# Last batch's epilogue split into 128-row tiles: attention output, projection, layer norms and FFN pipelined per tile across all engines

A Trainium2 kernel in raw Bass, reviewed for correctness before it was run.

## The reference

~~~python
import numpy as np
import jax
import jax.numpy as jnp
def _softmax(x, axis=-1):
    return jax.nn.softmax(x, axis=axis)
def _gelu(x):
    return jax.nn.gelu(x, approximate=True)
def _silu(x):
    return jax.nn.silu(x)
def _sigmoid(x):
    return jax.nn.sigmoid(x)
def _layernorm(x, axis=-1, eps=1e-05):
    m = jnp.mean(x, axis=axis, keepdims=True)
    v = jnp.var(x, axis=axis, keepdims=True)
    return (x - m) / jnp.sqrt(v + eps)
def _scatter_add(tgt, idx, src, axis=0):
    return tgt.at[idx].add(src)
def _segment_sum(src, seg, n):
    return jax.ops.segment_sum(src, seg, n)
kernel_name = 'mk_xattn_ffn_d1_seqx_r8_1d4a5e'
def setup_inputs(seed: int=0):
    np.random.seed(seed)
    _w = jnp.asarray
    def _rec_inputs():
        import jax
        import jax.numpy as jnp
        _rk = jax.random.key(seed)
        x = -0.000125 + 0.9999 * jax.random.normal(jax.random.fold_in(_rk, 1), (4, 256, 128), jnp.float32)
        _lenS = 256 - jax.random.randint(jax.random.fold_in(_rk, 7), (4,), 0, max(1, 256 // 4) + 1, jnp.int32)
        _lenS2 = 512 - jax.random.randint(jax.random.fold_in(_rk, 8), (4,), 0, max(1, 512 // 4) + 1, jnp.int32)
        _ctx_768P = jax.random.normal(jax.random.fold_in(_rk, 11), (4, 16, 96), jnp.float32)
        _ctx_768c = jax.random.dirichlet(jax.random.fold_in(_rk, 511), 0.3 * jnp.ones((16,), jnp.float32), (4, 512))
        _ctx_768t = jnp.einsum('bsk,bkd->bsd', _ctx_768c, _ctx_768P)
        _ctx_768t = _ctx_768t * jax.lax.rsqrt(jnp.mean(jnp.square(_ctx_768t)) + 1e-12) * 0.953939
        ctx_768 = 0.00272024 + 0.999456 * (_ctx_768t + 0.3 * jax.random.normal(jax.random.fold_in(_rk, 611), (4, 512, 96), jnp.float32))
        return (x, ctx_768)
    x, ctx_768 = _rec_inputs()
    def _L0_xattn_setup():
        import jax, jax.numpy as jnp
        import numpy as np
        HEADS = 16
        DIM_HEAD = 64
        SCALE = DIM_HEAD ** (-0.5)
        QUERY_DIM = 128
        CONTEXT_DIM = 96
        INNER_DIM = HEADS * DIM_HEAD
        key = jax.random.key(seed)
        ks = jax.random.split(key, 7)
        B, Nq, Nk = (8, 512, 77)
        x = jax.random.normal(ks[0], (B, Nq, QUERY_DIM), dtype=jnp.float32)
        context = jax.random.normal(ks[1], (B, Nk, CONTEXT_DIM), dtype=jnp.float32)
        Wq = jax.random.normal(ks[2], (QUERY_DIM, INNER_DIM), dtype=jnp.float32) * QUERY_DIM ** (-0.5)
        Wk = jax.random.normal(ks[3], (CONTEXT_DIM, INNER_DIM), dtype=jnp.float32) * CONTEXT_DIM ** (-0.5)
        Wv = jax.random.normal(ks[4], (CONTEXT_DIM, INNER_DIM), dtype=jnp.float32) * CONTEXT_DIM ** (-0.5)
        Wo = jax.random.normal(ks[5], (INNER_DIM, QUERY_DIM), dtype=jnp.float32) * INNER_DIM ** (-0.5)
        bo = jnp.zeros((QUERY_DIM,), dtype=jnp.float32)
        return {'x': x, 'context': context, 'Wq': Wq, 'Wk': Wk, 'Wv': Wv, 'Wo': Wo, 'bo': bo}
    _L0_xattn_all = _L0_xattn_setup()
    _L0_xattn_in = {k: v for k, v in _L0_xattn_all.items() if k in ('Wq', 'Wk', 'Wv', 'Wo', 'bo')}
    del _L0_xattn_all
    def _L0_ffn_setup():
        import jax, jax.numpy as jnp
        import numpy as np
        B, S, D, F, E = (2, 256, 128, 512, 8)
        LN_EPS = 1e-05
        def _xavier(key, shape, fan_in, fan_out):
            a = np.sqrt(6.0 / (fan_in + fan_out))
            return jax.random.uniform(key, shape, jnp.float32, -a, a)
        key = jax.random.key(seed)
        ks = jax.random.split(key, 8)
        tgt = jax.random.normal(ks[0], (B, S, D), jnp.float32)
        router_w = _xavier(ks[1], (E, D), D, E)
        router_b = jnp.zeros((E,), jnp.float32)
        w1 = _xavier(ks[2], (E, D, F), D, F)
        b1 = jnp.zeros((E, F), jnp.float32)
        w2 = _xavier(ks[3], (E, F, D), F, D)
        b2 = jnp.zeros((E, D), jnp.float32)
        gamma = jnp.ones((D,), jnp.float32)
        beta = jnp.zeros((D,), jnp.float32)
        return {'tgt': tgt, 'router_w': router_w, 'router_b': router_b, 'w1': w1, 'b1': b1, 'w2': w2, 'b2': b2, 'gamma': gamma, 'beta': beta}
    _L0_ffn_all = _L0_ffn_setup()
    _L0_ffn_in = {k: v for k, v in _L0_ffn_all.items() if k in ('router_w', 'router_b', 'w1', 'b1', 'w2', 'b2', 'gamma', 'beta')}
    del _L0_ffn_all
    return {'x': x, 'ctx_768': ctx_768, 'L0_xattn_Wq': _L0_xattn_in['Wq'], 'L0_xattn_Wk': _L0_xattn_in['Wk'], 'L0_xattn_Wv': _L0_xattn_in['Wv'], 'L0_xattn_Wo': _L0_xattn_in['Wo'], 'L0_xattn_bo': _L0_xattn_in['bo'], 'L0_ffn_router_w': _L0_ffn_in['router_w'], 'L0_ffn_router_b': _L0_ffn_in['router_b'], 'L0_ffn_w1': _L0_ffn_in['w1'], 'L0_ffn_b1': _L0_ffn_in['b1'], 'L0_ffn_w2': _L0_ffn_in['w2'], 'L0_ffn_b2': _L0_ffn_in['b2'], 'L0_ffn_gamma': _L0_ffn_in['gamma'], 'L0_ffn_beta': _L0_ffn_in['beta']}
def reference(x, ctx_768, L0_xattn_Wq, L0_xattn_Wk, L0_xattn_Wv, L0_xattn_Wo, L0_xattn_bo, L0_ffn_router_w, L0_ffn_router_b, L0_ffn_w1, L0_ffn_b1, L0_ffn_w2, L0_ffn_b2, L0_ffn_gamma, L0_ffn_beta):
    import jax
    import jax.numpy as jnp
    def _L0_xattn_ref(x, context, Wq, Wk, Wv, Wo, bo):
        import jax, jax.numpy as jnp
        import numpy as np
        HEADS = 16
        DIM_HEAD = 64
        SCALE = DIM_HEAD ** (-0.5)
        QUERY_DIM = 128
        CONTEXT_DIM = 96
        INNER_DIM = HEADS * DIM_HEAD
        B, Nq, _ = x.shape
        Nk = context.shape[1]
        q = x @ Wq
        k = context @ Wk
        v = context @ Wv
        q = q.reshape(B, Nq, HEADS, DIM_HEAD).transpose(0, 2, 1, 3)
        k = k.reshape(B, Nk, HEADS, DIM_HEAD).transpose(0, 2, 1, 3)
        v = v.reshape(B, Nk, HEADS, DIM_HEAD).transpose(0, 2, 1, 3)
        sim = jnp.einsum('bhid,bhjd->bhij', q, k) * SCALE
        attn = jax.nn.softmax(sim, axis=-1)
        out = jnp.einsum('bhij,bhjd->bhid', attn, v)
        out = out.transpose(0, 2, 1, 3).reshape(B, Nq, INNER_DIM)
        return out @ Wo + bo
    def _L0_ffn_ref(tgt, router_w, router_b, w1, b1, w2, b2, gamma, beta):
        import jax, jax.numpy as jnp
        import numpy as np
        B, S, D, F, E = (2, 256, 128, 512, 8)
        LN_EPS = 1e-05
        def _xavier(key, shape, fan_in, fan_out):
            a = np.sqrt(6.0 / (fan_in + fan_out))
            return jax.random.uniform(key, shape, jnp.float32, -a, a)
        logits = jnp.einsum('bsd,ed->bse', tgt, router_w) + router_b
        rw = jax.nn.softmax(logits, axis=-1)
        rw = jnp.zeros_like(rw).at[..., 0].set(1.0)
        h = jax.nn.relu(jnp.einsum('bsd,edf->besf', tgt, w1) + b1[None, :, None, :])
        eo = jnp.einsum('besf,efd->besd', h, w2) + b2[None, :, None, :]
        tgt2 = jnp.einsum('besd,bse->bsd', eo, rw)
        x = tgt + tgt2
        mean = jnp.mean(x, axis=-1, keepdims=True)
        var = jnp.mean(jnp.square(x - mean), axis=-1, keepdims=True)
        return (x - mean) * jax.lax.rsqrt(var + LN_EPS) * gamma + beta
    x = x + _L0_xattn_ref(_layernorm(x, axis=-1), ctx_768, L0_xattn_Wq, L0_xattn_Wk, L0_xattn_Wv, L0_xattn_Wo, L0_xattn_bo)
    x = x + _L0_ffn_ref(_layernorm(x, axis=-1), L0_ffn_router_w, L0_ffn_router_b, L0_ffn_w1, L0_ffn_b1, L0_ffn_w2, L0_ffn_b2, L0_ffn_gamma, L0_ffn_beta)
    return x
_drawn_inputs = setup_inputs
def setup_inputs(seed=0):
    import zlib
    import numpy as np
    out = dict(_drawn_inputs(seed))
    spreads = {'L0_xattn_bo': (0.0, 0.1),
     'L0_ffn_router_b': (0.0, 0.1),
     'L0_ffn_b1': (0.0, 0.1),
     'L0_ffn_b2': (0.0, 0.1),
     'L0_ffn_gamma': (1.0, 0.2),
     'L0_ffn_beta': (0.0, 0.1)}
    factors = {}
    for name, (base, spread) in spreads.items():
        noise = np.random.default_rng([zlib.crc32(name.encode()), seed]).standard_normal(out[name].shape)
        drawn = base * np.exp(spread * noise) if base else spread * noise
        out[name] = jnp.asarray(drawn.astype(out[name].dtype))
    for name, factor in factors.items():
        out[name] = (out[name] * factor).astype(out[name].dtype)
    return out
~~~

## The kernel before

This version passed the check below.

Parts that the change does not touch are left out, as marked.

~~~python
from contextlib import ExitStack
import concourse.bass as bass
from concourse import mybir
ALU = mybir.AluOpType
ACT = mybir.ActivationFunctionType
F32 = mybir.dt.float32
F32R = mybir.dt.float32r
AX_X = mybir.AxisListType.X
EPS = 1e-5
def xattn_ffn_kernel(nc, x, ctxT, Wq, Wk, Wv, Wo, bo, w1, b1T, w2, b2, gamma, beta, out):
    P = 128
    N, D = x.shape
    C, NKB = ctxT.shape
    INNER = Wq.shape[1]
    DH = 64
    H = INNER // DH
    F = w1.shape[1]
    B = 4
    NQ, NK = N // B, NKB // B
    PAIRS = H // 2
    UNITS = B * PAIRS
    QT, KT, TT = NQ // P, NK // P, NQ // P
    NT = N // P
    FC = F // P
    LN_GROUPS = ((0, 2), (2, 8))
    XT_GROUPS = ((0, 2), (2, 6), (6, 8))
    HALF = INNER // 2
    SCALE = DH ** -0.5
    assert D == P and NK == 512 and QT == 2 and KT == 4 and FC == 4 and PAIRS == 8 and C <= P
    with ExitStack() as ctx:
        def sb(name, shape, dt=F32):
            return ctx.enter_context(nc.sbuf_tensor(name, shape, dt))
        def bank(name):
            return ctx.enter_context(nc.psum_tensor(name, [P, 512], F32))
        def sem(name):
            return ctx.enter_context(nc.semaphore(name))
# ... lines 37 to 74 left out
        credits = sb("credits", [P, 4])
        xbo = sb("xbo", [P, NT, D])
        x2 = sb("x2", [P, TT, D])
        x2b = sb("x2b", [P, TT, D])
        t_sb = sb("t_sb", [P, TT, D])
        tb2 = sb("tb2", [P, TT, D])
        tT = sb("tT", [D, NQ])
        hid = sb("hid", [P, FC, NQ])
        y_sb = sb("y_sb", [P, TT, D])
        yg = sb("yg", [P, TT, D])
        out_sb = sb("out_sb", [P, NT, D])
        score_bank = [bank(f"score_bank{i}") for i in range(2)]
        ptr_bank = bank("ptr_bank")
        pv_bank = bank("pv_bank")
        q_bank, k_bank = bank("q_bank"), bank("k_bank")
        v_bank = bank("v_bank")
        last_ptr = (ptr_bank, q_bank, k_bank, score_bank[0])
        tail_bank = (*score_bank, q_bank, k_bank)
        wo_bank = bank("wo_bank")
        ld_x0, ld_x1 = sem("ld_x0"), sem("ld_x1")
        ld_wq, ld_wk, ld_wv = ([sem(f"{w}{h}") for h in range(2)] for w in ("ld_wq", "ld_wk", "ld_wv"))
        ld_ctx0, ld_ctx1 = sem("ld_ctx0"), sem("ld_ctx1")
        ld_wo, ld_ffn, ld_rows = sem("ld_wo"), sem("ld_ffn"), sem("ld_rows")
        ld_cv = [sem("ld_cv0"), sem("ld_cv1")]
        consts_made = sem("consts_made")
        ctx_hi_made, ctx_lo_made = sem("ctx_hi_made"), sem("ctx_lo_made")
        ctx_rest = sem("ctx_rest")
        wk_hi_made, wk_lo_made = sem("wk_hi_made"), sem("wk_lo_made")
        wq_hi_made, wq_lo_made = sem("wq_hi_made"), sem("wq_lo_made")
        wv_hi_made, wv_lo_made = sem("wv_hi_made"), sem("wv_lo_made")
        w_rest = sem("w_rest")
        ln1_stats, ln1_aggr, ln1_eps, ln1_rstd = sem("ln1_stats"), sem("ln1_aggr"), sem("ln1_eps"), sem("ln1_rstd")
        xn_made, xT_done, xT_hi_made, xT_lo_made = sem("xn_made"), sem("xT_done"), sem("xT_hi_made"), sem("xT_lo_made")
        xbo_made = sem("xbo_made")
        q_done, q_hi_made, q_lo_made = sem("q_done"), sem("q_hi_made"), sem("q_lo_made")
        q_doubled = [sem("q_doubled0"), sem("q_doubled1")]
        k_done, k_hi_made, k_lo_made = sem("k_done"), sem("k_hi_made"), sem("k_lo_made")
        v_done, v_kept = sem("v_done"), sem("v_kept")
        scored, maxed, exped = sem("scored"), sem("maxed"), sem("exped")
        rden_made, normed, transposed = sem("rden_made"), sem("normed"), sem("transposed")
        ptr_kept = sem("ptr_kept")
        pv_done, attn_kept, wo_done = sem("pv_done"), sem("attn_kept"), sem("wo_done")
        ln2_stats, ln2_aggr, ln2_eps, ln2_rstd = (sem(s) for s in ("ln2_stats", "ln2_aggr", "ln2_eps", "ln2_rstd"))
        t_made, tb2_made = sem("t_made"), sem("tb2_made")
        ffn_done = sem("ffn_done")
        ffn_kept = sem("ffn_kept")
        y_made, ln3_stats, ln3_aggr, ln3_eps, ln3_rstd = (sem(s) for s in ("y_made", "ln3_stats", "ln3_aggr", "ln3_eps", "ln3_rstd"))
        wo_kept = sem("wo_kept")
        x2b_made, yg_made = sem("x2b_made"), sem("yg_made")
        out_made, stored = sem("out_made"), sem("stored")
        tail_hid = sem("tail_hid")
        tail_relu = [sem("tail_relu_act"), sem("tail_relu_dve")]
        def cols(b, n):
            return slice(b * n, b * n + n) if isinstance(b, int) else bass.ds(b * n, n)
        def after(b):
            return nc.s_assert_within(b + 1, 1, B - 1,
                                      skip_runtime_bounds_check_because="used only where b < B - 1")
        def before(b):
            return (b * (B - 1)) // B
        def when(eng, holds, cond, emit):
            if holds:
                emit()
            else:
                with eng.If(cond()):
                    emit()
        block = ctx.enter_context(nc.Block())
        @block.sync
        def _(sp):
# ... lines 143 to 153 left out
            def double_queries(u, par):
                sp.wait_ge(q_hi_made, u + 1)
                for h in range(2):
                    src, dst = slice(h * DH, h * DH + DH), slice(DH - h * DH, P - h * DH)
                    sp.dma_start(q_hh[dst, par, h, :].bitcast(F32), q_hh[src, par, h, :].bitcast(F32)).then_inc(q_doubled[par], 16)
            def move_context(half, bb):
                for dst, src in ((cv_hi[half], ctx_hi), (cv_lo[half], ctx_lo)):
                    sp.dma_start(dst[:, :].bitcast(F32), src[:, cols(bb, NK)].bitcast(F32)).then_inc(ld_cv[half], 16)
            sp.wait_ge(ctx_hi_made, 1)
            sp.wait_ge(ctx_lo_made, 1)
# ... lines 164 to 166 left out
            for k, row in enumerate((bo, b2, gamma, beta)):
                sp.dma_start(rows[:, k, :], row.partition_broadcast(P)).then_inc(ld_rows, 16)
            sp.dma_start(w1_sb[:, :], w1).then_inc(ld_ffn, 16)
            sp.dma_start(w2_sb[:, :, :], w2.rearrange("(c p) d -> p c d", p=P)).then_inc(ld_ffn, 16)
            sp.dma_start(b1_sb[:, :], b1T).then_inc(ld_ffn, 16)
            def store(fb):
                sp.dma_start(out[cols(fb, NQ), :].rearrange("(t p) d -> p t d", p=P),
                             out_sb[:, cols(fb, TT), :]).then_inc(stored, 16)
            with sp.Fori(0, B) as b:
                for p in range(PAIRS):
# ... lines 177 to 187 left out
                    if p == 1:
                        with sp.If(b > 1):
                            sp.wait_ge(out_made, before(b) * TT + 1)
                            store(before(before(b)))
            sp.wait_ge(out_made, (B - 1) * TT + 1)
            store(B - 2)
            for t in range((B - 1) * TT, NT):
                sp.wait_ge(out_made, t + 2)
                sp.dma_start(out[t * P:t * P + P, :], out_sb[:, t, :]).then_inc(stored, 16)
            sp.wait_ge(stored, 16 * (B - 1 + TT))
        @block.gpsimd
        def _(pool):
            nc.gpsimd.memset(ident[:, :], 0.0).then_inc(consts_made, 1)
            nc.gpsimd.memset(neghalf[:, :], -0.5).then_inc(consts_made, 1)
            nc.gpsimd.memset(eps[:, :], EPS).then_inc(consts_made, 1)
            pool.wait_ge(consts_made, 3)
            nc.gpsimd.affine_select(out=ident[:, :], in_=ident[:, :], compare_op=ALU.not_equal, fill=1.0,
                                    base=0, pattern=[[-1, P]], channel_multiplier=1).then_inc(consts_made, 1)
            def rstd1(g):
                tiles = slice(*LN_GROUPS[g])
                pool.wait_ge(ln1_aggr, tiles.stop)
                nc.gpsimd.tensor_tensor(ve1[:, tiles], mv1[:, tiles, 1], eps[:, tiles], ALU.add).then_inc(ln1_eps, 1)
                pool.wait_ge(ln1_eps, g + 1)
                nc.gpsimd.tensor_tensor(rs1[:, tiles], ve1[:, tiles], neghalf[:, tiles], ALU.pow).then_inc(ln1_rstd, 1)
            def split(hi, lo, full, s_made, base):
                nc.gpsimd.tensor_copy(hi, full).then_inc(s_made, 1)
                pool.wait_ge(s_made, base + 1)
                nc.gpsimd.tensor_tensor(lo, full, hi.bitcast(F32), ALU.subtract).then_inc(s_made, 1)
            rstd1(0)
            upper = slice(HALF, INNER)
            pool.wait_ge(ld_wv[1], 16)
            split(wv_hi[:, upper], wv_lo[:, upper], wv_sb[:, upper], w_rest, 0)
            pool.wait_ge(ld_wk[1], 16)
            split(wk_hi[:, upper], wk_lo[:, upper], wk_sb[:, upper], w_rest, 2)
            pool.wait_ge(ld_wq[1], 16)
            split(wq_hi[:, upper], wq_lo[:, upper], wq_sb[:, upper], w_rest, 4)
            rstd1(1)
            pool.wait_ge(ld_ctx1, 16)
            for b in range(1, B):
                c = cols(b, NK)
                split(ctx_hi[:, c], ctx_lo[:, c], ctx_sb[:, c], ctx_rest, 2 * b - 2)
            pool.wait_ge(ld_rows, 4 * 16)
            pool.wait_ge(ld_x0, 16)
            pool.wait_ge(ld_x1, 16)
            nc.gpsimd.tensor_tensor(xbo[:, :, :], x_sb[:, :, :],
                                    bo_b.unsqueeze(1).to_broadcast([P, NT, D]), ALU.add).then_inc(xbo_made, 1)
            def per_tile(row):
                return row.unsqueeze(1).to_broadcast([P, TT, D])
            with pool.Fori(0, B) as b:
                pool.wait_ge(ln2_aggr, b * TT + TT)
                nc.gpsimd.tensor_tensor(ve2[:, :], mv2[:, :, 1], eps[:, 0:TT], ALU.add).then_inc(ln2_eps, 1)
                pool.wait_ge(ln2_eps, b + 1)
                nc.gpsimd.tensor_tensor(rs2[:, :], ve2[:, :], neghalf[:, 0:TT], ALU.pow).then_inc(ln2_rstd, 1)
                nc.gpsimd.tensor_tensor(x2b[:, :, :], x2[:, :, :], per_tile(beta_b), ALU.add).then_inc(x2b_made, 1)
                pool.wait_ge(t_made, b * TT + TT)
                nc.gpsimd.tensor_tensor(tb2[:, :, :], t_sb[:, :, :], per_tile(b2_b), ALU.add).then_inc(tb2_made, 1)
                pool.wait_ge(ln3_aggr, b * TT + TT)
                nc.gpsimd.tensor_tensor(ve3[:, :], mv3[:, :, 1], eps[:, 0:TT], ALU.add).then_inc(ln3_eps, 1)
                pool.wait_ge(ln3_eps, b + 1)
                nc.gpsimd.tensor_tensor(rs3[:, :], ve3[:, :], neghalf[:, 0:TT], ALU.pow).then_inc(ln3_rstd, 1)
        @block.scalar
        def _(act):
            act.dma_start(ctx_sb[:, 0:NK], ctxT[:, 0:NK]).then_inc(ld_ctx0, 16)
            def keep_xT_hi(g, src):
                lo, hi = XT_GROUPS[g]
                act.wait_ge(xT_done, g + 1)
                nc.scalar.activation(xnT_hi[:, lo * P:hi * P], src[:, 0:(hi - lo) * P], ACT.Copy).then_inc(xT_hi_made, 1)
            def keep_q_hi(u, par, src=q_bank):
                act.wait_ge(q_done, u + 1)
                for h in range(2):
                    r = slice(h * DH, h * DH + DH)
                    ins = nc.scalar.activation(q_hh[r, par, h, :], src[r, 0:NQ], ACT.Copy, scale=SCALE)
                ins.then_inc(q_hi_made, 1)
            def keep_k_hi(u, par, src=k_bank):
                act.wait_ge(k_done, u + 1)
                for h in range(2):
                    r = slice(h * DH, h * DH + DH)
                    ins = nc.scalar.activation(k_hl[r, par, h, :], src[r, :], ACT.Copy)
                ins.then_inc(k_hi_made, 1)
            def keep_values(n, half, kt, src=v_bank):
                act.wait_ge(v_done, n + 1)
                nc.scalar.activation(values[:, kt, half * HALF:half * HALF + HALF], src[:, :],
                                     ACT.Copy).then_inc(v_kept, 1)
            def exp_tile(n, par, i):
                act.wait_ge(maxed, n + 1)
                nc.scalar.activation(probs[:, i, :], score_bank[i % 2][:, :], ACT.Exp, bias=negmax[:, par, i:i + 1],
                                     accum_out=den[:, par, i:i + 1]).then_inc(exped, 1)
            def keep_transposed(n, par, i, src=ptr_bank):
                h, qt = i // QT, i % QT
                act.wait_ge(transposed, n + 1)
                nc.scalar.activation(probsT[:, par, h, :, qt * P:qt * P + P],
                                     src[:, :].rearrange("k (t q) -> k t q", t=KT),
                                     ACT.Copy).then_inc(ptr_kept, 1)
            def keep_tT(fb):
                act.wait_ge(ffn_done, fb * 4 + 1)
                nc.scalar.activation(tT[:, :], v_bank[:, 0:NQ], ACT.Copy).then_inc(ffn_kept, 1)
            def keep_hidden(fb, k):
                act.wait_ge(ld_ffn, 3 * 16)
                act.wait_ge(ffn_done, fb * 4 + 2 + k)
                for j in range(2):
                    c = 2 * k + j
                    ins = nc.scalar.activation(hid[:, c, :], v_bank[:, j * NQ:j * NQ + NQ], ACT.Relu,
                                               bias=b1_sb[:, c:c + 1])
                ins.then_inc(ffn_kept, 1)
            def high_half(hi, full, s_loaded, s_made):
                act.wait_ge(s_loaded, 16)
                nc.scalar.activation(hi, full, ACT.Copy).then_inc(s_made, 1)
            high_half(ctx_hi[:, 0:NK], ctx_sb[:, 0:NK], ld_ctx0, ctx_hi_made)
            high_half(wk_hi[:, 0:HALF], wk_sb[:, 0:HALF], ld_wk[0], wk_hi_made)
# ... lines 297 to 300 left out
            keep_q_hi(0, 0)
            act.wait_ge(q_hi_made, 1)
            for h in range(2):
                r, across = slice(h * DH, h * DH + DH), slice(DH - h * DH, P - h * DH)
                ins = nc.scalar.activation(q_hh[across, 0, h, :], q_hh[r, 0, h, :].bitcast(F32), ACT.Copy)
            ins.then_inc(q_doubled[0], 32)
            keep_k_hi(1, 1, score_bank[1])
            keep_q_hi(1, 1, wo_bank)
# ... lines 309 to 316 left out
            with act.Fori(0, B) as b:
                def slot(p):
                    par, nxt = p % 2, (p + 1) % 2
                    n = b * (4 * PAIRS) + 4 * p
                    for i in range(4):
# ... lines 322 to 326 left out
                        if i == 1:
                            when(act, p < PAIRS - 2, lambda: b < B - 1,
                                 lambda: keep_k_hi(b * PAIRS + p + 2, par))
                            if p in (4, 5):
                                when(act, False, lambda: b < 1, lambda: keep_xT_hi(p - 3, v_bank))
                            if p == 3:
                                when(act, False, lambda: b > 0, lambda: keep_tT(before(b)))
                            if p in (4, 5):
                                when(act, False, lambda: b > 0, lambda: keep_hidden(before(b), p - 4))
                    when(act, p < 4, lambda: b < B - 1,
                         lambda: keep_values(b * 8 + 4 + p, 1 if p < 4 else 0, p % 4))
                for p in range(PAIRS):
                    when(act, p < PAIRS - 1, lambda: b < B - 1, lambda: slot(p))
            for i in range(4):
                keep_transposed(UNITS * 4 - 4 + i, 1, i, last_ptr[i])
            keep_tT(B - 1)
            for c in range(0, FC, 2):
                act.wait_ge(tail_hid, c + 1)
                nc.scalar.activation(hid[:, c, :], tail_bank[c][:, 0:NQ], ACT.Relu,
                                     bias=b1_sb[:, c:c + 1]).then_inc(tail_relu[0], 1)
        @block.vector
        def _(dve):
            def stats(st, mv, src, tiles, s_stats, s_aggr, base, carrier=None):
                for k, t in enumerate(tiles):
                    nc.vector.bn_stats(st[:, t, :], src[:, t, :]).then_inc(s_stats, 1)
                for k, t in enumerate(tiles):
                    if isinstance(base, int):
                        dve.wait_ge(s_stats, base + k + 1)
                    elif k == 0:
                        dve.wait_ge(s_stats, base + len(tiles))
                        nc.vector.memset(carrier[:, :], 0.0)
                    nc.vector.bn_aggr(mv[:, t, :], st[:, t, :]).then_inc(s_aggr, 1)
            def apply_norm(dst, src, mv, rs, t, s_made):
                nc.vector.tensor_scalar(dst[:, t, :], src[:, t, :], mv[:, t, 0:1], rs[:, t:t + 1],
                                        ALU.subtract, ALU.mult).then_inc(s_made, 1)
            def low_half(lo, full, hi, s_made):
                nc.vector.tensor_tensor(lo, full, hi.bitcast(F32), ALU.subtract).then_inc(s_made, 1)
            def keep_xT_lo(g, src):
                lo, hi = XT_GROUPS[g]
                dve.wait_ge(xT_hi_made, g + 1)
                low_half(xnT_lo[:, lo * P:hi * P], src[:, 0:(hi - lo) * P], xnT_hi[:, lo * P:hi * P], xT_lo_made)
            def keep_q_lo(u, par, src=q_bank):
                dve.wait_ge(q_hi_made, u + 1)
                for h in range(2):
                    r = slice(h * DH, h * DH + DH)
                    ins = nc.vector.scalar_tensor_tensor(out=q_lo[r, par, :], in0=src[r, 0:NQ], scalar=SCALE,
                                                         in1=q_hh[r, par, h, :].bitcast(F32),
                                                         op0=ALU.mult, op1=ALU.subtract)
                ins.then_inc(q_lo_made, 1)
            def keep_k_lo(u, par, src=k_bank):
                dve.wait_ge(k_hi_made, u + 1)
                for h in range(2):
                    r, across = slice(h * DH, h * DH + DH), slice(DH - h * DH, P - h * DH)
                    ins = nc.vector.tensor_tensor(k_hl[across, par, h, :], src[r, :],
                                                  k_hl[r, par, h, :].bitcast(F32), ALU.subtract)
                ins.then_inc(k_lo_made, 1)
            def row_max(n, par, i):
                dve.wait_ge(scored, n + 1)
                nc.vector.tensor_reduce(negmax[:, par, i:i + 1], score_bank[i % 2][:, :], AX_X, ALU.max,
                                        negate=True).then_inc(maxed, 1)
            def row_rden(n, par, i):
                dve.wait_ge(exped, n + 1)
                nc.vector.reciprocal(rden[:, par, i:i + 1], den[:, par, i:i + 1]).then_inc(rden_made, 1)
            def row_norm(n, par, i):
                dve.wait_ge(rden_made, n + 1)
                nc.vector.tensor_scalar(probs[:, i, :], probs[:, i, :], rden[:, par, i:i + 1], None,
                                        ALU.mult).then_inc(normed, 1)
            def keep_attn(u, par):
                dve.wait_ge(pv_done, u + 1)
                nc.vector.tensor_copy(attnT[:, par, :], pv_bank[:, 0:NQ]).then_inc(attn_kept, 1)
            def residual(fb):
                dve.wait_ge(wo_done, fb * PAIRS + PAIRS)
                dve.wait_ge(xbo_made, 1)
                dve.wait_ge(out_made, fb * TT + 1)
                xr = xbo[:, 2 * fb:2 * fb + TT, :] if isinstance(fb, int) else xbo[:, bass.ds(fb * TT, TT), :]
                nc.vector.tensor_tensor(x2[:, :, :], wo_bank[:, 0:NQ].rearrange("p (t d) -> p t d", t=TT), xr,
                                        ALU.add).then_inc(wo_kept, 1)
                dve.wait_ge(wo_kept, fb + 2)
                stats(st2, mv2, x2, range(TT), ln2_stats, ln2_aggr, fb * TT, carrier2)
            def norm2(fb):
                dve.wait_ge(ln2_rstd, fb + 1)
                for t in range(TT):
                    apply_norm(t_sb, x2, mv2, rs2, t, t_made)
            def finish_y(fb, done):
                dve.wait_ge(ffn_done, done)
                dve.wait_ge(tb2_made, fb + 1)
                nc.vector.tensor_tensor(y_sb[:, :, :], v_bank[:, 0:NQ].rearrange("p (t d) -> p t d", t=TT),
                                        tb2[:, :, :], ALU.add).then_inc(ffn_kept, 1)
            def y_stats(fb, kept):
                dve.wait_ge(ffn_kept, kept)
                stats(st3, mv3, y_sb, range(TT), ln3_stats, ln3_aggr, fb * TT, carrier3)
            def last_sum(fb):
                dve.wait_ge(ln3_rstd, fb + 1)
                for t in range(TT):
                    nc.vector.scalar_tensor_tensor(out=yg[:, t, :], in0=y_sb[:, t, :], scalar=mv3[:, t, 0:1],
                                                   in1=gamma_b, op0=ALU.subtract, op1=ALU.mult).then_inc(yg_made, 1)
                dve.wait_ge(x2b_made, fb + 1)
                for t in range(TT):
                    dve.wait_ge(yg_made, fb * TT + t + 1)
                    o = out_sb[:, fb * TT + t, :] if isinstance(fb, int) else \
                        out_sb[:, bass.ds(fb * TT + t, 1), :].rearrange("p t d -> p (t d)")
                    nc.vector.scalar_tensor_tensor(out=o, in0=yg[:, t, :], scalar=rs3[:, t:t + 1],
                                                   in1=x2b[:, t, :], op0=ALU.mult, op1=ALU.add).then_inc(out_made, 1)
            nc.vector.memset(credits[:, 0:1], 0.0).then_inc(ffn_kept, 4)
            nc.vector.memset(credits[:, 1:2], 0.0).then_inc(wo_kept, 1)
            nc.vector.memset(credits[:, 2:3], 0.0).then_inc(out_made, 1)
            nc.vector.memset(credits[:, 3:4], 0.0).then_inc(ptr_kept, 1)
            def stats1(g):
                stats(st1, mv1, x_sb, range(*LN_GROUPS[g]), ln1_stats, ln1_aggr, LN_GROUPS[g][0])
            def norm1(g, tiles):
                dve.wait_ge(ln1_rstd, g + 1)
                for t in tiles:
                    apply_norm(xn, x_sb, mv1, rs1, t, xn_made)
            dve.wait_ge(ld_x0, 16)
            stats1(0)
            dve.wait_ge(ctx_hi_made, 1)
            low_half(ctx_lo[:, 0:NK], ctx_sb[:, 0:NK], ctx_hi[:, 0:NK], ctx_lo_made)
            dve.wait_ge(wk_hi_made, 1)
# ... lines 445 to 465 left out
            with dve.Fori(0, B) as b:
                def slot(p):
                    par, nxt = p % 2, (p + 1) % 2
                    n = b * (4 * PAIRS) + 4 * p
                    for i in range(4):
# ... lines 471 to 497 left out
                        if i == 3 and p in (1, 2, 3):
                            when(dve, False, lambda: b < 1, lambda: norm1(1, range(2 * p, 2 * p + 2)))
                        if i == 2 and p == 1:
                            when(dve, False, lambda: b > 0, lambda: residual(before(b)))
                        if i == 0 and p == 2:
                            when(dve, False, lambda: b > 0, lambda: norm2(before(b)))
                        if i == 2 and p == 6:
                            when(dve, False, lambda: b > 0, lambda: finish_y(before(b), before(b) * 4 + 4))
                        if i == 3 and p == 6:
                            when(dve, False, lambda: b > 0, lambda: y_stats(before(b), before(b) * 4 + 8))
                        if i == 1 and p == 7:
                            when(dve, False, lambda: b > 0, lambda: last_sum(before(b)))
                for p in range(PAIRS):
                    when(dve, p < PAIRS - 1, lambda: b < B - 1, lambda: slot(p))
            row_rden(UNITS * 4 - 1, 1, 3)
            row_norm(UNITS * 4 - 1, 1, 3)
            keep_attn(UNITS - 2, 0)
            last_sum(B - 2)
            keep_attn(UNITS - 1, 1)
            residual(B - 1)
            norm2(B - 1)
            for c in range(1, FC, 2):
                dve.wait_ge(tail_hid, c + 1)
                nc.vector.tensor_scalar(hid[:, c, :], tail_bank[c][:, 0:NQ], b1_sb[:, c:c + 1], 0.0,
                                        ALU.add, ALU.max).then_inc(tail_relu[1], 1)
            finish_y(B - 1, (B - 1) * 4 + 2)
            y_stats(B - 1, B * 4 + 2)
            last_sum(B - 1)
        @block.tensor
        def _(pe):
            def three(dst, w, m, start=True):
                (w_hi, w_lo), (m_hi, m_lo) = w, m
                nc.tensor.matmul(dst, w_hi, m_hi, start=start, stop=False)
                nc.tensor.matmul(dst, w_hi, m_lo, start=False, stop=False)
                return nc.tensor.matmul(dst, w_lo, m_hi, start=False, stop=True)
            def transpose_x(g, dst):
                lo, hi = XT_GROUPS[g]
                pe.wait_ge(xn_made, hi)
                for t in range(lo, hi):
                    ins = nc.tensor.transpose(dst[:, (t - lo) * P:(t - lo) * P + P], xn[:, t, :], ident[:, :])
                ins.then_inc(xT_done, 1)
            def project_q(p, bb, dst=q_bank):
                c = slice(p * P, p * P + P)
                three(dst[:, 0:NQ], (wq_hi[:, c], wq_lo[:, c]),
                      (xnT_hi[:, cols(bb, NQ)], xnT_lo[:, cols(bb, NQ)])).then_inc(q_done, 1)
            def project_k(p, bb, dst=k_bank):
                c = slice(p * P, p * P + P)
                three(dst[:, :], (wk_hi[:, c], wk_lo[:, c]),
                      (ctx_hi[:, cols(bb, NK)], ctx_lo[:, cols(bb, NK)])).then_inc(k_done, 1)
            def value_piece(chi, clo, half, kt, dst=v_bank):
                k, c = slice(kt * P, kt * P + P), slice(half * HALF, half * HALF + HALF)
                three(dst[:, :], (chi[:, k], clo[:, k]), (wv_hi[:, c], wv_lo[:, c])).then_inc(v_done, 1)
            def score(par, i):
                h, qt = i // QT, i % QT
                q, r = slice(qt * P, qt * P + P), slice(h * DH, h * DH + DH)
                nc.tensor.matmul(score_bank[i % 2][:, :], q_hh[:, par, h, q], k_hl[:, par, h, :], start=True, stop=False)
                nc.tensor.matmul(score_bank[i % 2][:, :], q_lo[r, par, q], k_hl[r, par, h, :],
                                 start=False, stop=True).then_inc(scored, 1)
            def transpose_probs(i, dst=ptr_bank):
                for kt in range(KT):
                    ins = nc.tensor.transpose(dst[:, kt * P:kt * P + P], probs[:, i, kt * P:kt * P + P],
                                              ident[:, :])
                ins.then_inc(transposed, 1)
            def times_values(p, par, key_tiles):
                for kt in key_tiles:
                    for h in range(2):
                        c = (2 * p + h) * DH
                        ins = nc.tensor.matmul(pv_bank[h * DH:h * DH + DH, 0:NQ], values[:, kt, c:c + DH],
                                               probsT[:, par, h, kt, :], start=(kt == 0), stop=(kt == KT - 1))
                if kt == KT - 1:
                    ins.then_inc(pv_done, 1)
            def out_project(p, par):
                for t in range(TT):
                    ins = nc.tensor.matmul(wo_bank[:, t * D:t * D + D], attnT[:, par, t * P:t * P + P],
                                           wo_sb[:, p, :], start=(p == 0 and t == 0), stop=(p == PAIRS - 1),
                                           skip_group_check=True)
                ins.then_inc(wo_done, 1)
            def ffn_piece(k, fb):
                if k == 0:
                    pe.wait_ge(t_made, fb * TT + TT)
                    for t in range(TT):
                        ins = nc.tensor.transpose(v_bank[:, t * P:t * P + P], t_sb[:, t, :], ident[:, :])
                elif k < 3:
                    pe.wait_ge(ffn_kept, fb * 4 + 4 + k)
                    for j in range(2):
                        c = 2 * (k - 1) + j
                        ins = nc.tensor.matmul(v_bank[:, j * NQ:j * NQ + NQ], w1_sb[:, c * P:c * P + P], tT[:, :],
                                               start=True, stop=True)
                else:
                    pe.wait_ge(ffn_kept, fb * 4 + 4 + 3)
                    for t in range(TT):
                        for c in range(FC):
                            ins = nc.tensor.matmul(v_bank[:, t * D:t * D + D], hid[:, c, t * P:t * P + P],
                                                   w2_sb[:, c, :], start=(c == 0), stop=(c == FC - 1))
                ins.then_inc(ffn_done, 1)
            pe.wait_ge(ctx_lo_made, 1)
            pe.wait_ge(wk_lo_made, 1)
# ... lines 595 to 620 left out
            with pe.Fori(0, B) as b:
                def slot(p):
# ... lines 623 to 625 left out
                    for i in range(4):
# ... lines 627 to 634 left out
                        pe.wait_ge(normed, n + i + 1)
                        pe.wait_ge(ptr_kept, n + i + 1)
                        transpose_probs(i)
                        if i == 0:
# ... lines 639 to 643 left out
                            def out_project_before():
                                pe.wait_ge(attn_kept, before(b) * PAIRS + PAIRS - 1 if p == 0 else u - 1)
                                if p == 2:
                                    pe.wait_ge(wo_kept, b + 1)
# ... lines 648 to 676 left out
                        if i == 3:
                            def next_value_piece():
# ... lines 679 to 681 left out
                                if 3 <= p <= 6:
                                    pe.wait_ge(ffn_kept, b * 4 + p - 2)
                                if p == 0:
                                    pe.wait_ge(w_rest, 2)
                                half = 1 if p < 4 else 0
                                pe.wait_ge(ld_cv[half], (b + 1) * 32)
                                value_piece(cv_hi[half], cv_lo[half], half, p % 4)
                            when(pe, p < 4, lambda: b < B - 1, next_value_piece)
                for p in range(PAIRS):
                    when(pe, p < PAIRS - 1, lambda: b < B - 1, lambda: slot(p))
            pe.wait_ge(ptr_kept, UNITS * 4 - 3)
            for i in range(4):
                if i == 3:
                    pe.wait_ge(attn_kept, UNITS - 2)
                    out_project(PAIRS - 3, 1)
                    times_values(PAIRS - 2, 0, range(KT))
                pe.wait_ge(normed, UNITS * 4 - 3 + i)
                transpose_probs(i, last_ptr[i])
            pe.wait_ge(attn_kept, UNITS - 1)
            out_project(PAIRS - 2, 0)
            pe.wait_ge(ptr_kept, UNITS * 4 + 1)
            times_values(PAIRS - 1, 1, range(KT))
            pe.wait_ge(attn_kept, UNITS)
            out_project(PAIRS - 1, 1)
            ffn_piece(0, B - 1)
            pe.wait_ge(ffn_kept, B * 4 + 1)
            for c in range(FC):
                nc.tensor.matmul(tail_bank[c][:, 0:NQ], w1_sb[:, c * P:c * P + P], tT[:, :],
                                 start=True, stop=True).then_inc(tail_hid, 1)
            for c in range(FC):
                pe.wait_ge(tail_relu[c % 2], c // 2 + 1)
                for t in range(TT):
                    ins = nc.tensor.matmul(v_bank[:, t * D:t * D + D], hid[:, c, t * P:t * P + P], w2_sb[:, c, :],
                                           start=(c == 0 and t == 0), stop=(c == FC - 1), skip_group_check=True)
            ins.then_inc(ffn_done, 1)
def kernel(x, ctx_768, L0_xattn_Wq, L0_xattn_Wk, L0_xattn_Wv, L0_xattn_Wo, L0_xattn_bo,
           L0_ffn_router_w, L0_ffn_router_b, L0_ffn_w1, L0_ffn_b1, L0_ffn_w2, L0_ffn_b2,
           L0_ffn_gamma, L0_ffn_beta):
    import numpy as np
    import concourse.bacc as bacc
    from concourse.bass_utils import run_bass_kernel_spmd
    B, NQ, D = x.shape
    C = ctx_768.shape[2]
    P = 128
    arrays = {
        "x": np.asarray(x).reshape(B * NQ, D),
        "ctxT": np.asarray(ctx_768).transpose(2, 0, 1).reshape(C, -1),
        "Wq": np.asarray(L0_xattn_Wq),
        "Wk": np.asarray(L0_xattn_Wk),
        "Wv": np.asarray(L0_xattn_Wv),
# ... lines 732 to 742 left out
    args = [nc.dram_tensor(k, v.shape, mybir.dt.from_np(v.dtype), kind="ExternalInput").ap()
            for k, v in arrays.items()]
    args.append(nc.dram_tensor("out", (B * NQ, D), F32, kind="ExternalOutput").ap())
# ... lines 746 to 749 left out
~~~

## The change

After the batch loop, the last head pair and the last batch's FFN ran on all 256 rows at once. The change runs every stage of that tail per 128-row tile: values, output projection, residual, layer norm, transpose, both FFN matmuls and the final norm. In every stage but the output projection, which stays in `wo_bank`, each tile gets its own PSUM banks, taken from banks that have gone idle, and new `tail_*` semaphores hand tiles between engines. GpSimd's loop is shortened to three batches and its last batch is written out per tile. On VectorE the centring by the mean is moved ahead of the wait for the reciprocal deviation.

~~~diff
--- before.py
+++ after.py
@@ -88,9 +88,10 @@
         pv_bank = bank("pv_bank")
         q_bank, k_bank = bank("q_bank"), bank("k_bank")
         v_bank = bank("v_bank")
         last_ptr = (ptr_bank, q_bank, k_bank, score_bank[0])
-        tail_bank = (*score_bank, q_bank, k_bank)
+        tail_pv_bank, tail_tT_bank, tail_y_bank = (score_bank[1], pv_bank), (v_bank, pv_bank), (v_bank, score_bank[1])
+        tail_hid_bank = ((q_bank, k_bank), (ptr_bank, score_bank[0]))
         wo_bank = bank("wo_bank")
         ld_x0, ld_x1 = sem("ld_x0"), sem("ld_x1")
         ld_wq, ld_wk, ld_wv = ([sem(f"{w}{h}") for h in range(2)] for w in ("ld_wq", "ld_wk", "ld_wv"))
         ld_ctx0, ld_ctx1 = sem("ld_ctx0"), sem("ld_ctx1")
@@ -121,10 +122,12 @@
         y_made, ln3_stats, ln3_aggr, ln3_eps, ln3_rstd = (sem(s) for s in ("y_made", "ln3_stats", "ln3_aggr", "ln3_eps", "ln3_rstd"))
         wo_kept = sem("wo_kept")
         x2b_made, yg_made = sem("x2b_made"), sem("yg_made")
         out_made, stored = sem("out_made"), sem("stored")
-        tail_hid = sem("tail_hid")
+        tail_pv, tail_attn, tail_wo, tail_x2 = sem("tail_pv"), sem("tail_attn"), sem("tail_wo"), sem("tail_x2")
+        tail_tT, tail_tT_kept, tail_hid = sem("tail_tT"), sem("tail_tT_kept"), sem("tail_hid")
         tail_relu = [sem("tail_relu_act"), sem("tail_relu_dve")]
+        tail_y, tail_y_kept = sem("tail_y"), sem("tail_y_kept")
         def cols(b, n):
             return slice(b * n, b * n + n) if isinstance(b, int) else bass.ds(b * n, n)
         def after(b):
             return nc.s_assert_within(b + 1, 1, B - 1,
@@ -232,9 +235,9 @@
             nc.gpsimd.tensor_tensor(xbo[:, :, :], x_sb[:, :, :],
                                     bo_b.unsqueeze(1).to_broadcast([P, NT, D]), ALU.add).then_inc(xbo_made, 1)
             def per_tile(row):
                 return row.unsqueeze(1).to_broadcast([P, TT, D])
-            with pool.Fori(0, B) as b:
+            with pool.Fori(0, B - 1) as b:
                 pool.wait_ge(ln2_aggr, b * TT + TT)
                 nc.gpsimd.tensor_tensor(ve2[:, :], mv2[:, :, 1], eps[:, 0:TT], ALU.add).then_inc(ln2_eps, 1)
                 pool.wait_ge(ln2_eps, b + 1)
                 nc.gpsimd.tensor_tensor(rs2[:, :], ve2[:, :], neghalf[:, 0:TT], ALU.pow).then_inc(ln2_rstd, 1)
@@ -244,8 +247,21 @@
                 pool.wait_ge(ln3_aggr, b * TT + TT)
                 nc.gpsimd.tensor_tensor(ve3[:, :], mv3[:, :, 1], eps[:, 0:TT], ALU.add).then_inc(ln3_eps, 1)
                 pool.wait_ge(ln3_eps, b + 1)
                 nc.gpsimd.tensor_tensor(rs3[:, :], ve3[:, :], neghalf[:, 0:TT], ALU.pow).then_inc(ln3_rstd, 1)
+            def rstd_of_tile(ve, rs, mv, t, s_aggr, s_eps, s_rstd):
+                pool.wait_ge(s_aggr, (B - 1) * TT + t + 1)
+                nc.gpsimd.tensor_tensor(ve[:, t:t + 1], mv[:, t, 1:2], eps[:, 0:1], ALU.add).then_inc(s_eps, 1)
+                pool.wait_ge(s_eps, B + t)
+                nc.gpsimd.tensor_tensor(rs[:, t:t + 1], ve[:, t:t + 1], neghalf[:, 0:1], ALU.pow).then_inc(s_rstd, 1)
+            for t in range(TT):
+                rstd_of_tile(ve2, rs2, mv2, t, ln2_aggr, ln2_eps, ln2_rstd)
+            for t in range(TT):
+                nc.gpsimd.tensor_tensor(x2b[:, t, :], x2[:, t, :], beta_b, ALU.add).then_inc(x2b_made, 1)
+                pool.wait_ge(t_made, (B - 1) * TT + t + 1)
+                nc.gpsimd.tensor_tensor(tb2[:, t, :], t_sb[:, t, :], b2_b, ALU.add).then_inc(tb2_made, 1)
+            for t in range(TT):
+                rstd_of_tile(ve3, rs3, mv3, t, ln3_aggr, ln3_eps, ln3_rstd)
         @block.scalar
         def _(act):
             act.dma_start(ctx_sb[:, 0:NK], ctxT[:, 0:NK]).then_inc(ld_ctx0, 16)
             def keep_xT_hi(g, src):
@@ -338,13 +354,17 @@
                 for p in range(PAIRS):
                     when(act, p < PAIRS - 1, lambda: b < B - 1, lambda: slot(p))
             for i in range(4):
                 keep_transposed(UNITS * 4 - 4 + i, 1, i, last_ptr[i])
-            keep_tT(B - 1)
-            for c in range(0, FC, 2):
-                act.wait_ge(tail_hid, c + 1)
-                nc.scalar.activation(hid[:, c, :], tail_bank[c][:, 0:NQ], ACT.Relu,
-                                     bias=b1_sb[:, c:c + 1]).then_inc(tail_relu[0], 1)
+            for t in range(TT):
+                act.wait_ge(tail_tT, t + 1)
+                nc.scalar.activation(tT[:, t * P:t * P + P], tail_tT_bank[t][:, 0:P], ACT.Copy).then_inc(tail_tT_kept, 1)
+            for t in range(TT):
+                act.wait_ge(tail_hid, 2 * t + 1)
+                for c in (0, 1):
+                    ins = nc.scalar.activation(hid[:, c, t * P:t * P + P], tail_hid_bank[t][0][:, c * P:c * P + P],
+                                               ACT.Relu, bias=b1_sb[:, c:c + 1])
+                ins.then_inc(tail_relu[0], 1)
         @block.vector
         def _(dve):
             def stats(st, mv, src, tiles, s_stats, s_aggr, base, carrier=None):
                 for k, t in enumerate(tiles):
@@ -414,20 +434,24 @@
                                         tb2[:, :, :], ALU.add).then_inc(ffn_kept, 1)
             def y_stats(fb, kept):
                 dve.wait_ge(ffn_kept, kept)
                 stats(st3, mv3, y_sb, range(TT), ln3_stats, ln3_aggr, fb * TT, carrier3)
+            def scale_centred(t):
+                nc.vector.scalar_tensor_tensor(out=yg[:, t, :], in0=y_sb[:, t, :], scalar=mv3[:, t, 0:1],
+                                               in1=gamma_b, op0=ALU.subtract, op1=ALU.mult).then_inc(yg_made, 1)
+            def add_x2(fb, t):
+                dve.wait_ge(yg_made, fb * TT + t + 1)
+                o = out_sb[:, fb * TT + t, :] if isinstance(fb, int) else \
+                    out_sb[:, bass.ds(fb * TT + t, 1), :].rearrange("p t d -> p (t d)")
+                nc.vector.scalar_tensor_tensor(out=o, in0=yg[:, t, :], scalar=rs3[:, t:t + 1],
+                                               in1=x2b[:, t, :], op0=ALU.mult, op1=ALU.add).then_inc(out_made, 1)
             def last_sum(fb):
                 dve.wait_ge(ln3_rstd, fb + 1)
                 for t in range(TT):
-                    nc.vector.scalar_tensor_tensor(out=yg[:, t, :], in0=y_sb[:, t, :], scalar=mv3[:, t, 0:1],
-                                                   in1=gamma_b, op0=ALU.subtract, op1=ALU.mult).then_inc(yg_made, 1)
+                    scale_centred(t)
                 dve.wait_ge(x2b_made, fb + 1)
                 for t in range(TT):
-                    dve.wait_ge(yg_made, fb * TT + t + 1)
-                    o = out_sb[:, fb * TT + t, :] if isinstance(fb, int) else \
-                        out_sb[:, bass.ds(fb * TT + t, 1), :].rearrange("p t d -> p (t d)")
-                    nc.vector.scalar_tensor_tensor(out=o, in0=yg[:, t, :], scalar=rs3[:, t:t + 1],
-                                                   in1=x2b[:, t, :], op0=ALU.mult, op1=ALU.add).then_inc(out_made, 1)
+                    add_x2(fb, t)
             nc.vector.memset(credits[:, 0:1], 0.0).then_inc(ffn_kept, 4)
             nc.vector.memset(credits[:, 1:2], 0.0).then_inc(wo_kept, 1)
             nc.vector.memset(credits[:, 2:3], 0.0).then_inc(out_made, 1)
             nc.vector.memset(credits[:, 3:4], 0.0).then_inc(ptr_kept, 1)
@@ -512,18 +536,48 @@
             row_rden(UNITS * 4 - 1, 1, 3)
             row_norm(UNITS * 4 - 1, 1, 3)
             keep_attn(UNITS - 2, 0)
             last_sum(B - 2)
-            keep_attn(UNITS - 1, 1)
-            residual(B - 1)
-            norm2(B - 1)
-            for c in range(1, FC, 2):
-                dve.wait_ge(tail_hid, c + 1)
-                nc.vector.tensor_scalar(hid[:, c, :], tail_bank[c][:, 0:NQ], b1_sb[:, c:c + 1], 0.0,
-                                        ALU.add, ALU.max).then_inc(tail_relu[1], 1)
-            finish_y(B - 1, (B - 1) * 4 + 2)
-            y_stats(B - 1, B * 4 + 2)
-            last_sum(B - 1)
+            def tail_keep_attn(t):
+                dve.wait_ge(tail_pv, t + 1)
+                nc.vector.tensor_copy(attnT[:, 1, t * P:t * P + P], tail_pv_bank[t][:, 0:P]).then_inc(tail_attn, 1)
+            def stats_of_tile(st, mv, src, t, s_stats, s_aggr):
+                nc.vector.bn_stats(st[:, t, :], src[:, t, :]).then_inc(s_stats, 1)
+                dve.wait_ge(s_stats, (B - 1) * TT + t + 1)
+                nc.vector.bn_aggr(mv[:, t, :], st[:, t, :]).then_inc(s_aggr, 1)
+            def tail_residual(t):
+                dve.wait_ge(tail_wo, t + 1)
+                nc.vector.tensor_tensor(x2[:, t, :], wo_bank[:, t * D:t * D + D], xbo[:, (B - 1) * TT + t, :],
+                                        ALU.add).then_inc(tail_x2, 1)
+                dve.wait_ge(tail_x2, t + 1)
+                stats_of_tile(st2, mv2, x2, t, ln2_stats, ln2_aggr)
+            dve.wait_ge(out_made, (B - 1) * TT + 1)
+            for t in range(TT):
+                tail_keep_attn(t)
+                tail_residual(t)
+            for t in range(TT):
+                dve.wait_ge(ln2_rstd, B + t)
+                apply_norm(t_sb, x2, mv2, rs2, t, t_made)
+            for t in range(TT):
+                dve.wait_ge(tail_hid, 2 * t + 2)
+                for c in (2, 3):
+                    ins = nc.vector.tensor_scalar(hid[:, c, t * P:t * P + P],
+                                                  tail_hid_bank[t][1][:, (c - 2) * P:(c - 2) * P + P],
+                                                  b1_sb[:, c:c + 1], 0.0, ALU.add, ALU.max)
+                ins.then_inc(tail_relu[1], 1)
+            for t in range(TT):
+                dve.wait_ge(tail_y, t + 1)
+                dve.wait_ge(tb2_made, B + t)
+                nc.vector.tensor_tensor(y_sb[:, t, :], tail_y_bank[t][:, 0:D], tb2[:, t, :],
+                                        ALU.add).then_inc(tail_y_kept, 1)
+                dve.wait_ge(tail_y_kept, t + 1)
+                stats_of_tile(st3, mv3, y_sb, t, ln3_stats, ln3_aggr)
+            for t in range(TT):
+                scale_centred(t)
+            for t in range(TT):
+                dve.wait_ge(ln3_rstd, B + t)
+                dve.wait_ge(x2b_made, B + t)
+                add_x2(B - 1, t)
         @block.tensor
         def _(pe):
             def three(dst, w, m, start=True):
                 (w_hi, w_lo), (m_hi, m_lo) = w, m
@@ -565,14 +619,14 @@
                         ins = nc.tensor.matmul(pv_bank[h * DH:h * DH + DH, 0:NQ], values[:, kt, c:c + DH],
                                                probsT[:, par, h, kt, :], start=(kt == 0), stop=(kt == KT - 1))
                 if kt == KT - 1:
                     ins.then_inc(pv_done, 1)
-            def out_project(p, par):
-                for t in range(TT):
+            def out_project(p, par, tiles=range(TT), s_done=wo_done):
+                for t in tiles:
                     ins = nc.tensor.matmul(wo_bank[:, t * D:t * D + D], attnT[:, par, t * P:t * P + P],
                                            wo_sb[:, p, :], start=(p == 0 and t == 0), stop=(p == PAIRS - 1),
                                            skip_group_check=True)
-                ins.then_inc(wo_done, 1)
+                ins.then_inc(s_done, 1)
             def ffn_piece(k, fb):
                 if k == 0:
                     pe.wait_ge(t_made, fb * TT + TT)
                     for t in range(TT):
@@ -696,25 +750,44 @@
                     out_project(PAIRS - 3, 1)
                     times_values(PAIRS - 2, 0, range(KT))
                 pe.wait_ge(normed, UNITS * 4 - 3 + i)
                 transpose_probs(i, last_ptr[i])
+            def tail_values(t):
+                for kt in range(KT):
+                    for h in range(2):
+                        c = (2 * (PAIRS - 1) + h) * DH
+                        ins = nc.tensor.matmul(tail_pv_bank[t][h * DH:h * DH + DH, 0:P], values[:, kt, c:c + DH],
+                                               probsT[:, 1, h, kt, t * P:t * P + P], start=(kt == 0), stop=(kt == KT - 1))
+                ins.then_inc(tail_pv, 1)
+            def tail_out_project(t):
+                pe.wait_ge(tail_attn, t + 1)
+                out_project(PAIRS - 1, 1, (t,), tail_wo)
+            pe.wait_ge(ptr_kept, UNITS * 4)
+            tail_values(0)
             pe.wait_ge(attn_kept, UNITS - 1)
             out_project(PAIRS - 2, 0)
+            tail_out_project(0)
             pe.wait_ge(ptr_kept, UNITS * 4 + 1)
-            times_values(PAIRS - 1, 1, range(KT))
-            pe.wait_ge(attn_kept, UNITS)
-            out_project(PAIRS - 1, 1)
-            ffn_piece(0, B - 1)
-            pe.wait_ge(ffn_kept, B * 4 + 1)
-            for c in range(FC):
-                nc.tensor.matmul(tail_bank[c][:, 0:NQ], w1_sb[:, c * P:c * P + P], tT[:, :],
-                                 start=True, stop=True).then_inc(tail_hid, 1)
-            for c in range(FC):
-                pe.wait_ge(tail_relu[c % 2], c // 2 + 1)
-                for t in range(TT):
-                    ins = nc.tensor.matmul(v_bank[:, t * D:t * D + D], hid[:, c, t * P:t * P + P], w2_sb[:, c, :],
-                                           start=(c == 0 and t == 0), stop=(c == FC - 1), skip_group_check=True)
-            ins.then_inc(ffn_done, 1)
+            tail_values(1)
+            pe.wait_ge(tail_x2, 1)
+            tail_out_project(1)
+            for t in range(TT):
+                pe.wait_ge(t_made, (B - 1) * TT + t + 1)
+                nc.tensor.transpose(tail_tT_bank[t][:, 0:P], t_sb[:, t, :], ident[:, :]).then_inc(tail_tT, 1)
+            for t in range(TT):
+                pe.wait_ge(tail_tT_kept, t + 1)
+                for c in range(FC):
+                    ins = nc.tensor.matmul(tail_hid_bank[t][c // 2][:, c % 2 * P:c % 2 * P + P],
+                                           w1_sb[:, c * P:c * P + P], tT[:, t * P:t * P + P], start=True, stop=True)
+                    if c % 2 == 1:
+                        ins.then_inc(tail_hid, 1)
+            for t in range(TT):
+                for c in range(FC):
+                    if c % 2 == 0:
+                        pe.wait_ge(tail_relu[c // 2], t + 1)
+                    ins = nc.tensor.matmul(tail_y_bank[t][:, 0:D], hid[:, c, t * P:t * P + P], w2_sb[:, c, :],
+                                           start=(c == 0), stop=(c == FC - 1))
+                ins.then_inc(tail_y, 1)
 def kernel(x, ctx_768, L0_xattn_Wq, L0_xattn_Wk, L0_xattn_Wv, L0_xattn_Wo, L0_xattn_bo,
            L0_ffn_router_w, L0_ffn_router_b, L0_ffn_w1, L0_ffn_b1, L0_ffn_w2, L0_ffn_b2,
            L0_ffn_gamma, L0_ffn_beta):
     import numpy as np
~~~

## The check

The check is the build for the chip, then a run in the instruction-level simulator with its race detector on. The run must end, and the outputs must be finite and agree with the reference within bounds. The ways it can end:

A. it passes
B. a data race: two accesses to the same memory (SBUF, PSUM or DRAM) that nothing orders, a PSUM bank conflict among them
C. a semaphore race: a wait that different increments can meet, or an increment or clear that is not ordered with a wait and can change what the wait sees
D. deadlock or hang: instructions wait on each other for ever, whether the build finds the cycle, the simulator stops, or the run times out
E. NaN or inf turns up in an output or on the way
F. wrong values: finite, but they differ from the reference by more than the check allows
G. a read of memory that was never written or still holds another tile's data, or an access out of bounds
H. the build refuses the kernel: no space, an operand or instruction that the hardware rules do not allow, or a check of the builder such as low-precision accumulation
I. the chip stops the program with an error

## The review, before the run

**PSUM banks.**
- `score_bank[1]`: its last exp precedes `normed` = 128, which PE waits for before the last transpose. `tail_values(0)` may therefore overwrite it. It is used again for y tile 1, long after PE's wait on `tail_attn` >= 1.
- `pv_bank`: `tail_values(1)` follows `attn_kept` >= 31, so `keep_attn(UNITS - 2, 0)` has read it. The transpose of tile 1 into it follows `tail_attn` >= 2.
- `v_bank`: the last reader is `finish_y(B - 2)`, ahead of `t_made` = 7 on VectorE. Its reuse for y tile 0 follows `tail_tT_kept`.
- `q_bank`, `k_bank`, `ptr_bank`, `score_bank[0]`: PE waits for `ptr_kept` >= 129 (credit 1 + 128 keeps) before the hidden matmuls.
- `wo_bank`: VectorE reads tile 0 after `tail_wo` >= 1. PE writes tile 1 only after `pe.wait_ge(tail_x2, 1)`, so the two never meet in the bank. Neither tile's last projection sets start, so the sums stay.
- Two start=True matmuls in one hidden bank clear bits, not data. Each is a complete group, so this is safe.

**Counts.**
- `ptr_kept` >= 128 means 127 keeps. Those include i = 0 and i = 2, the two heads of tile 0, which is what `tail_values(0)` reads. ACT may still be writing i = 3, but into other columns.
- `t_made`, `ln2_aggr`, `ln3_aggr`, `ln2_stats` and `ln3_stats` stand at 6 after three batches; the tail waits for 7 and 8.
- `ln2_eps`, `ln2_rstd`, `ln3_eps`, `ln3_rstd`, `x2b_made` and `tb2_made` stand at 3; the waits are `B + t` = 4 and 5.
- `tail_hid` reaches 4. ACT waits for 1 and 3, VectorE for 2 and 4.
- `out_made` goes from 7 to 8 and 9, as SP's `t + 2` expects.
- Each new semaphore has one incrementing engine. No wait depends on a later instruction of its own queue, and no cross-engine cycle appears.

**SBUF reuse.** `x2`, `x2b`, `t_sb`, `tb2`, `tT`, `hid`, `rs2` and `rs3` all have their batch-2 readers finished through `last_sum(B - 2)`, `tail_tT`, `tail_hid` or the aggregate semaphores. Slices and shapes agree: `mv[:, t, 1:2]` with `eps[:, 0:1]`, and mostly [128,128] elsewhere. The arithmetic is unchanged.

**Same-engine dependencies on VectorE.** This kernel puts a wait even between two instructions of one engine: `rden_made`, `yg_made`, `ln1_stats` and GpSimd's `ln2_eps` exist for that. The Trainium skill's page "VectorE: DVE Perf Modes" says the drain between instructions does not make such a read-after-write safe, a [P,1] scalar operand being its example.
- `x2` is covered by `tail_x2`, `y_sb` by `tail_y_kept`, `st2`/`st3` by their stats semaphores, and `mv2` by `ln2_rstd`.
- `mv3` is different. The old `last_sum` began with `dve.wait_ge(ln3_rstd, fb + 1)`. GpSimd raises that only after waiting on `ln3_aggr`, so it also proved that `bn_aggr` had written `mv3`.
- The tail calls `scale_centred(t)` for both tiles before `dve.wait_ge(ln3_rstd, B + t)`, and nothing there waits on `ln3_aggr`.
- Tile 0 survives. After `bn_aggr(0)`, VectorE waits for `tail_y_kept` >= 2 and `ln3_stats` >= 8, both raised by later VectorE instructions.
- Tile 1 does not. The sequence is `bn_aggr(mv3[:, 1, :])`, `scale_centred(0)`, `scale_centred(1)`, the last with `scalar=mv3[:, 1, 0:1]`. No wait stands between that write and that read.

The one intervening instruction may hide this on silicon: that page reports one VectorE instruction in between as enough. It is still no semaphore ordering, and a detector that tracks ordering by waits should report it. `scale_centred(1)` in the tail deserves the least trust. A wait for `ln3_aggr` >= `(B - 1) * TT + t + 1` before each call would close it.

Chances: A 20%, B 71%, C 2%, D 2%, E 1%, F 1%, G 1%, H 2%, I 0%.

Forecast: B

## The result

The version failed with a data race.

~~~text
RaceCondition: Single-core race (core 0)
READ(mv3) without proper synchronization with prior op WRITE(mv3) which is DVE instruction #652, but this READ is only synchronized with DVE instructions through #651.
Prior Instruction I-1492 : DVE BNStatsAggregate wait:S[ln3_stats]>=8 out=[dt.float32@mv3_set+2:[[4, 128], [1, 2]]] in=[dt.float32@st3_set+6:[[12, 128], [1, 6]]]  update:S[ln3_aggr]++1
Current Instruction I-1494 : DVE TensorScalarPtr out=[dt.float32@yg_set+128:[[256, 128], [1, 128]]] in=[dt.float32@y_sb_set+128:[[256, 128], [1, 128]], dt.float32@mv3_set+2:[[4, 128], [1, 1]], dt.float32@rows_set+256:[[512, 128], [1, 128]]] op0=AluOpType.subtract reverse0=False op1=AluOpType.mult reverse1=False apply_transpose=False is_tensor_scalar_addr=False is_scalar_tensor_tensor=True is_tensor_tensor_scan=False negate_second_output=False  update:S[yg_made]++1
~~~

## The repair

A later version passed the same check. Against the failing version:

~~~diff
--- before.py
+++ after.py
@@ -566,18 +566,19 @@
                 ins.then_inc(tail_relu[1], 1)
             for t in range(TT):
                 dve.wait_ge(tail_y, t + 1)
                 dve.wait_ge(tb2_made, B + t)
                 nc.vector.tensor_tensor(y_sb[:, t, :], tail_y_bank[t][:, 0:D], tb2[:, t, :],
                                         ALU.add).then_inc(tail_y_kept, 1)
                 dve.wait_ge(tail_y_kept, t + 1)
                 stats_of_tile(st3, mv3, y_sb, t, ln3_stats, ln3_aggr)
             for t in range(TT):
+                dve.wait_ge(ln3_aggr, (B - 1) * TT + t + 1)
                 scale_centred(t)
             for t in range(TT):
                 dve.wait_ge(ln3_rstd, B + t)
                 dve.wait_ge(x2b_made, B + t)
                 add_x2(B - 1, t)
         @block.tensor
         def _(pe):
             def three(dst, w, m, start=True):
                 (w_hi, w_lo), (m_hi, m_lo) = w, m
~~~

## Why

**The fault.** The change split `last_sum` into `scale_centred` and `add_x2`. In the batch loop `last_sum` still opens with `dve.wait_ge(ln3_rstd, fb + 1)`. In the tail the two helpers are called directly: both `scale_centred(t)` calls come first, and `dve.wait_ge(ln3_rstd, B + t)` follows only in the next loop, before `add_x2`.

That wait did two jobs. It covered `rs3`, which the centring does not read. It also covered `mv3`, which the centring does read through `scalar=mv3[:, t, 0:1]`. GpSimd raises `ln3_rstd` only after it has waited on `ln3_aggr`, and `ln3_aggr` is the semaphore that VectorE's `bn_aggr` raises when it has written `mv3`. Moving the centring ahead of the wait dropped that chain.

**The arithmetic of the message.** With B = 4 and TT = 2, tile 1's `bn_aggr` waits for `ln3_stats` >= (4 - 1) * 2 + 1 + 1 = 8, which is the wait printed on I-1492. Its output starts at `mv3_set+2`, the mean of tile 1. I-1494 writes `yg_set+128` and reads `y_sb_set+128` and `mv3_set+2`, so it is `scale_centred(1)`. It carries no wait.

The last wait that VectorE passed before it is the `ln3_stats` >= 8 on I-1492 itself. That wait is met by tile 1's `bn_stats`, the instruction just before, which fits #651. I-1492 is #652, and VectorE passes no wait between it and I-1494 that depends on its `ln3_aggr` increment. Hence "only synchronized with DVE instructions through #651".

Tile 0 is not reported. Its `bn_aggr` comes before tile 1's y addition and `bn_stats`, so the waits `tail_y_kept` >= 2 and `ln3_stats` >= 8 already cover it.

**The repair.** One line is added before each call: `dve.wait_ge(ln3_aggr, (B - 1) * TT + t + 1)`. It asks for 7 and then 8. After three batches the semaphore stands at 6, and the tail's two `bn_aggr` bring it to 7 and 8. So the wait for 8 can be met only when tile 1's `bn_aggr` has completed, and that is the missing order.

It is a cure and not a silencing, because it names the semaphore of the instruction that writes the data. It cannot hang, since both increments come from earlier instructions of the same queue. It also keeps the aim of the change: centring need not wait for GpSimd's reciprocal deviation.

The pass for t = 0 waits for 7, a value that the earlier waits already imply. By the message and the code, only the pass for t = 1 was needed. A version with that wait alone was not run.

The rest of the repaired tail is unchanged, and that version passed. The PSUM bank assignment, the other `tail_*` semaphores and GpSimd's per-tile code therefore have no part in the failure.

**Not settled.** No output values of the failing version are shown, so whether the read would have returned old bytes in the simulator is unknown.

## On a chip

Harm is possible but not shown. The Trainium skill's page "VectorE: DVE Perf Modes" reports that a [P,1] statistic from `tensor_reduce` is read stale as the very next instruction's scalar operand when no semaphore is waited on, and that one intervening VectorE instruction removes it. Here `scale_centred(0)` stands between, so correct values are likely by that measurement, but it did not cover `bn_aggr` and this version was not run on a chip.

## The review in hindsight

The review named the right pair of instructions and the right letter. The deciding step was asking what the removed wait had protected besides its own data: "so it also proved that `bn_aggr` had written `mv3`". It then treated the two tiles separately and found that "No wait stands between that write and that read" holds for tile 1 only, which is the tile in the message.

It also kept apart what the silicon may tolerate, with one instruction in between, and what a detector that follows waits accepts. The fix it proposed, a wait on `ln3_aggr` before each call, is the repair that passed.

## What to carry to other kernels

When an instruction is moved ahead of a wait, list every operand it reads or writes and find which wait ordered each of them. A wait on another engine's result often also proves, through that engine's own wait, that an earlier write of the same queue has landed. A read of what an earlier instruction of the same VectorE queue wrote needs such a proof too: in this run the detector did not accept program order alone for it, and the skill's measurements show that program order alone can give stale [P,1] scalars. When a loop is split per tile, check the last tile by itself, because earlier tiles may be covered by the waits of the tiles after them.
